# A change to a kernel

A Trainium2 kernel in raw Bass. Each change is traced through the code before it is run; then its result is given, and at the end why.

## The inputs

From the reference program:

~~~python
kernel_name = 'mk_macaron_d2_jaxref_r8_693ff9'
~~~

The reference program's inputs, by name, type and shape:

~~~text
L0_attn_hidden_states: float32 [4, 1024, 128]
L0_attn_in_proj_w: float32 [512, 128]
L0_attn_out_proj_w: float32 [128, 256]
L0_attn_conv_w_f: float32 [256, 4]
L0_attn_conv_b_f: float32 [256]
L0_attn_x_proj_w_f: float32 [40, 256]
L0_attn_dt_proj_w_f: float32 [256, 8]
L0_attn_dt_proj_b_f: float32 [256]
L0_attn_A_log_f: float32 [256, 16]
L0_attn_D_f: float32 [256]
L0_attn_conv_w_r: float32 [256, 4]
L0_attn_conv_b_r: float32 [256]
L0_attn_x_proj_w_r: float32 [40, 256]
L0_attn_dt_proj_w_r: float32 [256, 8]
L0_attn_dt_proj_b_r: float32 [256]
L0_attn_A_log_r: float32 [256, 16]
L0_attn_D_r: float32 [256]
L0_ffn_Wr1: float32 [128, 32]
L0_ffn_br1: float32 [32]
L0_ffn_Wr2: float32 [32, 8]
L0_ffn_br2: float32 [8]
L0_ffn_Ws1: float32 [128, 512]
L0_ffn_bs1: float32 [512]
L0_ffn_Ws2: float32 [512, 128]
L0_ffn_bs2: float32 [128]
L0_ffn_We1: float32 [8, 128, 512]
L0_ffn_be1: float32 [8, 512]
L0_ffn_We2: float32 [8, 512, 128]
L0_ffn_be2: float32 [8, 128]
L1_attn_w_in: float32 [384, 128]
L1_attn_b_in: float32 [384]
L1_attn_w_out: float32 [128, 128]
L1_attn_b_out: float32 [128]
L1_ffn_w1_w: float32 [512, 128]
L1_ffn_w1_s: float32 [512]
L1_ffn_w2_w: float32 [512, 128]
L1_ffn_w2_s: float32 [512]
L1_ffn_h1_w: float32 [512, 512]
L1_ffn_h1_s: float32 [512]
L1_ffn_h2_w: float32 [512, 512]
L1_ffn_h2_s: float32 [512]
L1_ffn_w3_w: float32 [128, 512]
L1_ffn_w3_s: float32 [128]
~~~

## The kernel

This version passes the check below. Parts that the changes do not touch are left out, as marked.

~~~python
from contextlib import ExitStack
import numpy as np
import concourse.bass as bass
from concourse import mybir
F32 = mybir.dt.float32
F32R = mybir.dt.float32r
ACT = mybir.ActivationFunctionType
ALU = mybir.AluOpType
AX = mybir.AxisListType.X
P = 128
NBATCH, SEQ = 4, 1024
TOKENS = NBATCH * SEQ
TILES = TOKENS // P
BLK = 512
# ... lines 15 to 17 left out
def wait(eng, sem, value):
    if not isinstance(value, int) or value > 0:
        eng.wait_ge(sem, value)
class Chain:
    def __init__(self, eng, sem, base=0):
        self.eng, self.sem, self.base, self.n = eng, sem, base, 0
    def step(self, ins):
        self.n += 1
        ins.then_inc(self.sem, 1)
        return ins
    def join(self):
        wait(self.eng, self.sem, self.base + self.n)
# ... lines 30 to 32 left out
    def sb(self, name, shape, dt=F32):
        return self.ctx.enter_context(self.nc.sbuf_tensor(f"{self.tag}_{name}", shape, dt))
    def ps(self, name, shape, dt=F32):
        return self.ctx.enter_context(self.nc.psum_tensor(f"{self.tag}_{name}", shape, dt))
    def sem(self, name):
        s = self.ctx.enter_context(self.nc.semaphore(f"{self.tag}_{name}"))
        self.sems.append(s)
        return s
# ... lines 41 to 46 left out
def norm_stats(nc, dve, chain, x_tile, stats, mv, spare):
# ... lines 48 to 50 left out
    chain.step(last)
    chain.join()
# ... lines 53 to 56 left out
def moe_ffn(nc, tag, x, ident, w):
    E = 8
# ... lines 59 to 61 left out
    with ExitStack() as ctx:
        ph = Phase(nc, ctx, tag)
        sb, sem = ph.sb, ph.sem
# ... lines 65 to 76 left out
        sels = sb("sels", [2 * E, E, P])
        sel = sb("sel", [2 * E, E, P], F32R)
# ... lines 79 to 109 left out
        s_pre = sem("pre")
# ... lines 111 to 133 left out
        with nc.Block() as block:
            @block.sync
            def _(sp):
                for dst, src in ((wr1s[:], w["wr1"]), (wr2[:], w["wr2"]), (br1[:], w["br1"]),
                                 (b1[:], w["b1"]), (bs2[:], w["bs2"]), (be2s[:], w["be2"]),
                                 (sels[:], w["route_sel"]), (rank[:], w["rank"])):
                    sp.dma_start(dst, src).then_inc(s_small, 16)
                for n, (kind, j) in enumerate(pieces):
                    if n >= NST:
                        sp.wait_ge(s_wsp, n - NST + 1)
                    src = (w["w1"], w["w2"])[kind][j]
                    sp.dma_start(wst[:, n % NST, :], src).then_inc(s_wst[n % NST], 16)
            @block.tensor
            def _(pe):
# ... lines 148 to 187 left out
                def bcast(b, e):
                    wait(pe, s_wbc, E * b + e)
                    pe.matmul(R[:], sel[:, e, :], wts[:], start=True, stop=True).then_inc(s_bc, 1)
# ... lines 191 to 232 left out
                pe.wait_ge(s_pre, 5)
# ... lines 234 to 245 left out
            def _(act):
# ... lines 247 to 289 left out
                act.wait_ge(s_pre, 5)
# ... lines 291 to 300 left out
            def _(dve):
# ... lines 302 to 306 left out
                def normalize(b):
                    wait(dve, s_rstd, b + 1)
                    wait(dve, s_xT, b)
                    for t in range(TPB):
                        last = dve.tensor_scalar(xn[:, t, :], x[:, bass.ds((b * TPB + t) * P, P)],
                                                 mv[:, t, 0:1], rstd[:, t:t + 1], ALU.subtract, ALU.mult)
                    last.then_inc(s_xn, 1)
                def split_x(b, par):
                    wait(dve, s_xh, b + 1)
                    dve.tensor_tensor(xl[:, par, :], T[:], xh[:, par, :].bitcast(F32), ALU.subtract)\
                       .then_inc(s_xl, 1)
                def gate(b, ch, n):
# ... lines 319 to 328 left out
                    if n == 0:
                        wait(dve, s_lg, b + 1)
                        ins = dve.tensor_copy(lg[:].rearrange("p t e -> p (t e)"), R[:, 0:TPB * E])
                        ch.step(ins)
                        return
                    ch.join()
                    if n == 1:
                        ins = dve.tensor_reduce(mx[:], lg[:], AX, ALU.max)
                    if n == 2:
                        dve.tensor_tensor(sh[:], lg[:], bc(mx), ALU.subtract).then_inc(s_sh, 1)
                        return
                    if n == 3:
                        wait(dve, s_ex, b + 1)
                        ins = dve.tensor_reduce(sm[:], ex[:], AX, ALU.add)
                    if n == 4:
                        ins = dve.reciprocal(rs[:], sm[:])
                    if n == 5:
                        ins = dve.tensor_tensor(gt[:], ex[:], bc(rs), ALU.mult)
                    if 6 <= n <= 10:
                        ins = first_of_equals(gt, top1, oh1, n - 6)
                    if n == 11:
                        ins = dve.scalar_tensor_tensor(gm[:], oh1[:], -2.0, gt[:], ALU.mult, ALU.add)
                    if 12 <= n <= 16:
                        ins = first_of_equals(gm, top2, oh2, n - 12)
                    if n == 17:
                        dve.tensor_tensor(dd[:], top2[:], top1[:], ALU.subtract).then_inc(s_dd, 1)
                        return
                    if n == 18:
                        wait(dve, s_tt, b + 1)
                        ins = dve.tensor_scalar(t1[:], tt[:], 1.0, None, ALU.add)
                    if n == 19:
                        ins = dve.reciprocal(wa[:], t1[:])
                    if n == 20:
                        ch.step(dve.tensor_tensor(wb[:], tt[:], wa[:], ALU.mult))
                        ins = dve.tensor_tensor(wtmp[:], oh1[:], bc(wa), ALU.mult)
                    if n == 21:
                        ins = dve.tensor_tensor(wsum[:], oh2[:], bc(wb), ALU.mult)
                    if n == 22:
                        ins = dve.tensor_tensor(wall[:], wsum[:], wtmp[:], ALU.add)
# ... lines 368 to 370 left out
                    if n == 24:
                        dve.tensor_tensor(w16[:, :, E:2 * E], wall[:], w16[:, :, 0:E], ALU.subtract)\
                           .then_inc(s_w, 1)
                        return
                    ch.step(ins)
                def update(b):
                    wait(dve, s_aT, b + 1)
                    xb = x[:, bass.ds(b * BLK, BLK)]
                    dve.scalar_tensor_tensor(xb, T[:], 0.5, xb, ALU.mult, ALU.add).then_inc(s_x, 1)
# ... lines 380 to 386 left out
                def total(b, par):
                    wait(dve, s_dn, JOBS * (b + 1))
                    wait(dve, s_acc, 7 * (b + 1))
                    dve.scalar_tensor_tensor(accf[:], Y[:, (par + E) % 2, :], bs2[:], acc[:],
                                             ALU.add, ALU.add).then_inc(s_yc, 1)
                def low(n):
                    kind, j = pieces[n]
                    dve.wait_ge(s_wsc, n + 1)
                    dve.tensor_tensor((w1l, w2l)[kind][:, j, :], wst[:, n % NST, :],
                                      (w1h, w2h)[kind][:, j, :].bitcast(F32), ALU.subtract).then_inc(s_wsp, 1)
                def run_block(b, par, first=False):
                    ch = Chain(dve, s_gch, GATED + CHAIN * b)
                    for j in range(JOBS):
                        q = (par + j) % 2
                        for k in range(KC):
# ... lines 402 to 404 left out
                            else:
                                wait(dve, s_raw, n + 1)
                                ch.step(dve.tensor_copy(hh[:, q, k, :], raw[:, k, :]))
                                ch.join()
                            if k == 0:
                                wait(dve, s_dn, JOBS * b + j - 1)
                            dve.tensor_tensor(hl[:, q, k, :], raw[:, k, :], hh[:, q, k, :].bitcast(F32),
                                              ALU.subtract).then_inc(s_hl, 1)
# ... lines 413 to 418 left out
                            for step in GATE.get((j, k), ()):
                                gate(b, ch, step)
# ... lines 421 to 440 left out
                dve.tensor_copy(wr1h[:], wr1s[:]).then_inc(s_pre, 1)
                dve.tensor_copy(be2h[:], be2s[:]).then_inc(s_pre, 1)
                dve.tensor_copy(sel[:], sels[:]).then_inc(s_pre, 1)
                dve.wait_ge(s_pre, 2)
                dve.tensor_tensor(wr1l[:], wr1s[:], wr1h[:].bitcast(F32), ALU.subtract).then_inc(s_pre, 1)
                dve.tensor_tensor(be2l[:], be2s[:], be2h[:].bitcast(F32), ALU.subtract).then_inc(s_pre, 1)
# ... lines 447 to 461 left out
            def _(pool):
                def rstd_of(b):
                    wait(pool, s_mv, b + 1)
                    pool.tensor_tensor(veps[:], mv[:, :, 1], eps[:], ALU.add).then_inc(s_ve, 1)
# ... lines 466 to 474 left out
                def run_block(b, par):
                    exp_second(b)
                    rstd_of(b + 1)
                    for e in range(1, E):
# ... lines 479 to 484 left out
                        pool.tensor_tensor(acc[:], src, prod[:, e % 2, :], ALU.add).then_inc(s_acc, 1)
# ... lines 486 to 498 left out
def ternary_ffn(nc, tag, x, ident, w):
# ... lines 500 to 503 left out
    with ExitStack() as ctx:
        ph = Phase(nc, ctx, tag)
        sb, sem = ph.sb, ph.sem
# ... lines 507 to 560 left out
        with nc.Block() as block:
            @block.sync
            def _(sp):
                sp.dma_start(scal[:], w["scales"]).then_inc(s_small, 16)
                for n in range(NW):
                    if n >= 4:
                        sp.wait_ge(s_wsp, n - 3)
                    sp.dma_start(wst[:, n % 4, :], w["w"][n]).then_inc(s_wst[n % 4], 16)
# ... lines 569 to 701 left out
            def _(dve):
                def norm(i, a, ch):
# ... lines 704 to 708 left out
                    for t in range(TPB):
                        last = dve.tensor_scalar(xn[:, t, :], x[:, bass.ds((b * TPB + t) * P, P)],
                                                 mv[:, t, 0:1], rstd[:, t:t + 1], ALU.subtract, ALU.mult)
                    last.then_inc(s_xn, 1)
                def split_x(i, a):
                    wait(dve, s_xh, 2 * i + a + 1)
                    dve.tensor_tensor(xl[:, a, :], T[:], xh[:, a, :].bitcast(F32), ALU.subtract)\
                       .then_inc(s_xl, 1)
                def split(n):
                    dve.wait_ge(s_wsc, n + 1)
                    dve.tensor_tensor(wl[:, n, :], wst[:, n % 4, :], wh[:, n, :].bitcast(F32), ALU.subtract)\
# ... lines 720 to 739 left out
                def low(i, s, a, k):
# ... lines 741 to 745 left out
                    dve.tensor_tensor(hl[:, a, s % 2, k, :], src[:, k, :], hh[:, a, s % 2, k, :].bitcast(F32),
                                      ALU.subtract).then_inc(s_hl, 1)
                def update(i, a):
                    wait(dve, s_aT, 2 * i + a + 1)
                    xb = x[:, bass.ds((2 * i + a) * BLK, BLK)]
                    dve.scalar_tensor_tensor(xb, T[:], 0.5, xb, ALU.mult, ALU.add).then_inc(s_x, 1)
# ... lines 752 to 777 left out
            def _(pool):
                def rstd_of(b):
                    wait(pool, s_mv, b + 1)
                    pool.tensor_tensor(veps[:], mv[:, :, 1], eps[:], ALU.add).then_inc(s_ve, 1)
                    wait(pool, s_ve, b + 1)
                    wait(pool, s_xn, b)
                    pool.tensor_tensor(rstd[:], veps[:], mhalf[:], ALU.pow).then_inc(s_rstd, 1)
                pool.memset(mhalf[:], -0.5).then_inc(s_cst, 1)
                pool.memset(eps[:], EPS).then_inc(s_cst, 1)
                pool.wait_ge(s_cst, 2)
                rstd_of(0)
                rstd_of(1)
                with pool.Fori(1, NPAIR + 1) as i:
                    rstd_of(2 * i)
                    rstd_of(2 * i + 1)
        ph.clear()
def mamba(nc, tag, x, ident, w):
    NS = 16
    DBC = 2 * 2 * NS
    DBL = DBC + 8
    HALF = 2
    NCH = SEQ // BLK
    TPS = SEQ // P
    PADW = 3
    PAIRS = NS * NCH
    UNITS = PAIRS * HALF
    TAPS = 4
# ... lines 805 to 811 stand in the diff
        uses = {}
        if d == 0 and stage in ("mid", "last", "tail"):
            uses.update({4: ("out", 0, 0), 6: ("out", 0, 1)})
        if d == 0 and stage in ("first", "mid", "last"):
            uses.update({8: ("z", 0, 0), 9: ("z", 0, 1), 10: ("z", 1, 0), 11: ("z", 1, 1)})
        if d == 1 and stage != "last":
            uses.update({1: ("T", 0, 0), 3: ("T", 0, 1), 5: ("x", 0, 0), 6: ("x", 0, 1),
                         7: ("x", 1, 0), 8: ("x", 1, 1)})
        if has_side(stage, d):
            uses.update({v: ("xproj", 0, c) for c, v in enumerate(XPROJ[d])})
            uses.update({v: ("dt", m % 2, m // 2) for m, v in enumerate(DTPROJ[d])})
        return uses
    def has_side(stage, d):
        return stage in ("first", "mid") or (stage, d) in (("pre", 1), ("last", 0))
    def has_scan(stage):
        return stage not in ("pre", "tail")
    HALVES = {"pre": [1], "first": [0, 1], "mid": [0, 1], "last": [0, 1], "tail": [0]}
    LIST = {st: [(d, v, u) for d in ds for v, u in sorted(uses_of(st, d).items())] for st, ds in HALVES.items()}
    COUNTED = {"O": lambda k: True, "D": lambda k: k in ("T", "out"), "A": lambda k: k not in ("T", "out")}
    def through(what, stage, i, d, v):
        n = lambda st: sum(COUNTED[what](u[0]) for _, _, u in LIST[st])
        base = 0
        if stage != "pre":
            base += n("pre")
        if stage in ("mid", "last", "tail"):
            base += n("first") + (i - 1) * n("mid")
        if stage == "tail":
            base += n("last") - n("mid")
        return base + sum(COUNTED[what](u[0]) for dd, vv, u in LIST[stage] if (dd, vv) <= (d, v))
    def all_halves(half, eng):
        half("pre", -1, 1)
        half("first", 0, 0)
        half("first", 0, 1)
        with eng.Fori(1, NBATCH - 1) as i:
            half("mid", i, 0)
            half("mid", i, 1)
        half("last", NBATCH - 1, 0)
        half("last", NBATCH - 1, 1)
        half("tail", NBATCH, 0)
    def side(i, d):
        return (i, 1, 2 * i + 1) if d == 0 else (i + 1, 0, 2 * (i + 1))
    with ExitStack() as ctx:
        ph = Phase(nc, ctx, tag)
        sb, sem = ph.sb, ph.sem
        wi = sb("wi", [P, 512])
        wih, wil = sb("wih", [P, 512], F32R), sb("wil", [P, 512], F32R)
        convw = sb("convw", [P, 2, HALF, 4])
        vecs = sb("vecs", [P, 3, 2, HALF])
        xpw = sb("xpw", [P, 2, HALF, DBL])
# ... lines 861 to 867 stand in the diff
        veps, rstd = sb("veps", [P, TILES]), sb("rstd", [P, TILES])
        xn = sb("xn", [P, TPS, P])
        xh, xl = sb("xh", [P, SEQ], F32R), sb("xl", [P, SEQ], F32R)
        xpad = sb("xpad", [P, HALF, SEQ + 2 * PADW])
        zs = sb("zs", [P, HALF, SEQ])
        xs = sb("xs", [P, 2, HALF, SEQ])
        dbl = sb("dbl", [DBL, SEQ])
        bcs = sb("bcs", [DBC, 2, SEQ], F32R)
        dt, u = sb("dt", [P, 2, HALF, SEQ]), sb("u", [P, 2, HALF, SEQ])
        RING = 4
        dA, bx = sb("dA", [P, RING, BLK]), sb("bx", [P, RING, BLK])
        H, hc = sb("H", [P, RING, BLK]), sb("hc", [P, RING, BLK])
        cb = sb("cb", [P, RING, BLK])
        ab, ee, ln, uu = (sb(n, [P, BLK]) for n in ("ab", "ee", "ln", "uu"))
        co, rl = sb("co", [P, BLK]), sb("rl", [P, 2, BLK])
        ys = sb("ys", [P, HALF, NCH, BLK])
        Y = ph.ps("Y", [P, 4, BLK])
        Bp = ph.ps("Bp", [P, 2, BLK])
        Cp = ph.ps("Cp", [P, BLK])
        O = ph.ps("O", [P, BLK])
        s_ld, s_sel = sem("ld"), sem("sel")
        s_cst, s_aexp, s_pre = sem("cst"), sem("aexp"), sem("pre")
        s_mv, s_ve, s_rstd = sem("mv"), sem("ve"), sem("rstd")
        s_gch = sem("gch")
        s_xn, s_xh = sem("xn"), sem("xh")
        s_O, s_Od, s_Oa = sem("O"), sem("Od"), sem("Oa")
# ... lines 894 to 899 stand in the diff
        s_hc, s_y = sem("hc"), sem("y")
        s_ye, s_g = sem("ye"), sem("g")
# ... lines 902 to 908 stand in the diff
            return slice(c * BLK, (c + 1) * BLK)
        with nc.Block() as block:
            @block.sync
# ... lines 912 to 921 stand in the diff
                    n, c, _ = units[d][2 * q]
                    Q = (2 * i + d) * PAIRS + q
                    if q == 0:
                        wait(pe, s_bcs, 2 * i + d + 1)
                    wait(pe, s_bx, 2 * (Q - 1))
                    pe.matmul(Bp[:, q % 2, :], sel[:, n, :], bcs[:, d, chunk(c)], start=True, stop=True)\
                      .then_inc(s_B, 1)
                    wait(pe, s_cb, Q)
                    pe.matmul(Cp[:], sel[:, NS + n, :], bcs[:, d, chunk(c)], start=True, stop=True)\
                      .then_inc(s_C, 1)
                def o_use(stage, i, d, v, use):
                    kind, part, c = use
                    ii, e, k = side(i, d)
                    wait(pe, s_Od, through("D", stage, i, d, v - 1))
                    wait(pe, s_Oa, through("A", stage, i, d, v - 1))
                    if kind == "T":
                        wait(pe, s_xn, ii + 1)
                        for t in range(TPB):
                            mm = pe.transpose(O[:, t * P:(t + 1) * P], xn[:, TPB * c + t, :], ident[:])
                    elif kind in ("x", "z"):
                        f = slice(part * P + (256 if kind == "z" else 0), (part + 1) * P + (256 if kind == "z" else 0))
                        pe.matmul(O[:], wih[:, f], xh[:, chunk(c)], start=True, stop=False)
                        pe.matmul(O[:], wil[:, f], xh[:, chunk(c)], start=False, stop=False)
                        mm = pe.matmul(O[:], wih[:, f], xl[:, chunk(c)], start=False, stop=True)
                    elif kind == "xproj":
                        wait(pe, s_xs, k + 1)
                        for h in range(HALF):
                            mm = pe.matmul(O[0:DBL, :], xpw[:, e, h, :], xs[:, e, h, chunk(c)],
                                           start=h == 0, stop=h == 1)
                    elif kind == "dt":
                        mm = pe.matmul(O[:], dtw[:, e, part, :], dbl[:, chunk(c)], start=True, stop=True)
                    else:
                        wait(pe, s_g, 4 * (i - 1) + 2 * c + 2)
                        for t in range(TPB):
                            for h in range(HALF):
                                mm = pe.matmul(O[:, t * P:(t + 1) * P], ys[:, h, c, t * P:(t + 1) * P],
                                               wo[:, h, :], start=h == 0, stop=h == 1)
                    mm.then_inc(s_O, 1)
                def add_y(i, d, v):
                    for h in range(HALF):
                        g = 2 * v + h
                        n, c, _ = units[d][g]
                        wait(pe, s_hc, (2 * i + d) * UNITS + g + 1)
                        if d == 0 and n == 0:
                            wait(pe, s_ye, 4 * (i - 1) + 2 * c + h + 1)
                        pe.matmul(Y[:, 2 * c + h, :], ident[:], hc[:, g % RING, :],
# ... lines 968 to 973 stand in the diff
                    for v in range(PAIRS):
                        if has_scan(stage):
                            if v + 2 < PAIRS:
                                rows(i, d, v + 2)
                        if v in uses:
                            o_use(stage, i, d, v, uses[v])
                        if has_scan(stage) and v:
# ... lines 981 to 987 stand in the diff
                nc.scalar.preload_act_table_set("natural_log_exp_and_others")
                act.wait_ge(s_ld, 16 * len(LOADS))
                act.activation(aneg[:], alog[:], ACT.Exp).then_inc(s_aexp, 1)
                act.activation(wih[:], wi[:], ACT.Copy).then_inc(s_aexp, 1)
                act.wait_ge(s_cst, 3)
                def o_read(stage, i, d, v, use):
                    kind, part, c = use
                    ii, e, k = side(i, d)
                    if kind == "out":
                        return
                    wait(act, s_O, through("O", stage, i, d, v))
                    if kind == "T":
                        act.activation(xh[:, chunk(c)], O[:], ACT.Copy).then_inc(s_xh, 1)
                    elif kind == "x":
                        act.activation(xpad[:, part, PADW + c * BLK:PADW + (c + 1) * BLK], O[:], ACT.Copy)\
                           .then_inc(s_Oa, 1)
                    elif kind == "z":
                        act.activation(zs[:, part, chunk(c)], O[:], ACT.Copy).then_inc(s_Oa, 1)
                    elif kind == "xproj":
                        wait(act, s_bcs, k)
                        act.activation(dbl[:, chunk(c)], O[0:DBL, :], ACT.Copy).then_inc(s_Oa, 1)
                    else:
                        m = 2 * c + part
                        b = vecs[:, 1, e, part:part + 1]
                        act.activation(ab[:], O[:], ACT.Abs, bias=b).then_inc(s_ab, 1)
                        wait(act, s_dt, 4 * k + m - 1)
                        act.activation(rl[:, m % 2, :], O[:], ACT.Relu, bias=b).then_inc(s_Oa, 1)
                def softplus(i, d, use):
                    kind, part, c = use
                    ii, e, k = side(i, d)
                    m = 2 * c + part
                    wait(act, s_ab, 4 * k + m + 1)
                    wait(act, s_dt, 4 * k + m)
                    act.activation(ee[:], ab[:], ACT.Exp, scale=-1.0).then_inc(s_ee, 1)
                    wait(act, s_ee, 4 * k + m + 1)
                    act.activation(uu[:], ee[:], ACT.Identity, bias=one[:])
                    act.activation(ln[:], ee[:], ACT.Ln, bias=one[:]).then_inc(s_ln, 1)
                def silus(i, d):
# ... lines 1026 to 1028 left out
                    for h in range(HALF):
# ... lines 1030 to 1038 left out
                def half(stage, i, d):
                    uses = uses_of(stage, d)
                    for v in range(PAIRS):
                        if has_scan(stage):
                            for g in (2 * v, 2 * v + 1):
                                n, c, h = units[d][g]
                                J = 2 * i + d
                                G, Q = J * UNITS + g, J * PAIRS + v
# ... lines 1047 to 1049 left out
                                    act.activation(cb[:, v % RING, :], Cp[:], ACT.Copy).then_inc(s_cb, 1)
                                if g == 0:
                                    wait(act, s_dt, 4 * (J + 1))
                                wait(act, s_scan, G - RING + 1)
                                act.activation(dA[:, g % RING, :], dt[:, d, h, chunk(c)], ACT.Exp,
                                               scale=aneg[:, d, h, n:n + 1]).then_inc(s_dA, 1)
                        if v - 2 in uses:
                            o_read(stage, i, d, v - 2, uses[v - 2])
                        if v - 3 in uses and uses[v - 3][0] == "dt":
                            softplus(i, d, uses[v - 3])
                        if v == SILU[d] and has_side(stage, d):
                            silus(i, d)
                all_halves(half, act)
            @block.vector
            def _(dve):
                dve.wait_ge(s_cst, 3)
                ch = Chain(dve, s_gch)
                for t in range(TILES):
                    last = dve.bn_stats(stats[:, t, :], x[:, t * P:(t + 1) * P])
                ch.step(last)
                ch.join()
                for t in range(TILES):
# ... lines 1072 to 1084 stand in the diff
                                                 mv[:, bass.ds(ii * TPS + t, 1), 0:1].rearrange("p a b -> p (a b)"),
                                                 rstd[:, bass.ds(ii * TPS + t, 1)], ALU.subtract, ALU.mult)
                    last.then_inc(s_xn, 1)
                def conv(i, d, n, ch):
                    ii, e, k = side(i, d)
                    s, h = n // HALF, n % HALF
                    if n == 0:
                        wait(dve, s_Oa, through("A", *x_last(i, d)))
                    off = PADW - s if e == 0 else PADW + s
                    src = xpad[:, h, off:off + SEQ]
                    tap = convw[:, e, h, TAPS - 1 - s:TAPS - s]
                    if s == 0:
                        ins = dve.tensor_scalar(xs[:, e, h, :], src, tap, None, ALU.mult)
                    else:
                        ch.join()
                        ins = dve.scalar_tensor_tensor(xs[:, e, h, :], src, tap, xs[:, e, h, :], ALU.mult, ALU.add)
                    if n < HALF * TAPS - 1:
                        ch.step(ins)
                    else:
                        ins.then_inc(s_cv, 1)
                def x_last(i, d):
                    if isinstance(i, int):
                        if i <= 0:
                            return ("pre", -1, 1, 8) if (i, d) in ((-1, 1), (0, 0)) else ("first", 0, 1, 8)
                        return "mid", i - 1, 1, 8
                    return ("mid", i, 1, 8) if d == 1 else ("mid", i, -1, 0)
                def split_rows(stage, i, d, ch):
                    ii, e, k = side(i, d)
                    wait(dve, s_Oa, through("A", stage, i, d, XPROJ[d][1]))
                    ch.step(dve.tensor_copy(bcs[:, e, :], dbl[0:DBC, :]))
                    ch.join()
                    dve.tensor_tensor(bcs[32:64, e, :], dbl[32:64, :], bcs[32:64, e, :].bitcast(F32), ALU.subtract)\
                       .then_inc(s_bcs, 1)
                def softplus(i, d, use, ch):
                    kind, part, c = use
                    ii, e, k = side(i, d)
                    m = 2 * c + part
# ... lines 1122 to 1130 stand in the diff
                        ch.step(dve.tensor_scalar(ys[:, h, c, :], xs[:, 0, h, chunk(c)], vecs[:, 2, 0, h:h + 1],
                                                  None, ALU.mult))
                    else:
                        ch.join()
                        ch.step(dve.scalar_tensor_tensor(ys[:, h, c, :], xs[:, 1, h, chunk(c)],
                                                         vecs[:, 2, 1, h:h + 1], ys[:, h, c, :],
                                                         ALU.mult, ALU.add))
                def gate(i):
                    wait(dve, s_y, (2 * i + 2) * UNITS)
                    wait(dve, s_gch, 1 + CH_SIDE + (CH_SIDE + CH_SKIP) * (2 * i + 2)
                         - (CH_SIDE if i is NBATCH - 1 else 0))
                    for k in range(4):
                        c, h = k // 2, k % 2
                        dve.tensor_tensor(ys[:, h, c, :], ys[:, h, c, :], Y[:, 2 * c + h, :], ALU.add)\
                           .then_inc(s_ye, 1)
                    wait(dve, s_zs, i + 1)
                    for k in range(4):
                        c, h = k // 2, k % 2
                        wait(dve, s_ye, 4 * i + k + 1)
                        dve.tensor_tensor(ys[:, h, c, :], ys[:, h, c, :], zs[:, h, chunk(c)], ALU.mult)\
                           .then_inc(s_g, 1)
                def half(stage, i, d):
                    uses = uses_of(stage, d)
                    J = 2 * i + d
                    ch = Chain(dve, s_gch, 1 if stage == "pre" else 1 + CH_SIDE + (CH_SIDE + CH_SKIP) * J)
                    for v in range(PAIRS):
                        if v == 0 and d == 1 and has_side(stage, d):
                            normalize(i + 1)
                        if has_scan(stage):
                            for g in (2 * v, 2 * v + 1):
                                n, c, h = units[d][g]
                                wait(dve, s_B, J * PAIRS + v + 1)
                                if g == 0:
                                    wait(dve, s_u, 4 * (J + 1))
                                dve.tensor_tensor(bx[:, g % RING, :], u[:, d, h, chunk(c)], Bp[:, v % 2, :],
                                                  ALU.mult).then_inc(s_bx, 1)
                                if g:
                                    scan(J, d, g - 1)
                            if v == PAIRS - 1:
                                scan(J, d, UNITS - 1)
                        if v == GATE and d == 0 and stage != "first":
                            gate(i - 1)
                        if has_side(stage, d):
                            if CONV[d] <= v < CONV[d] + HALF * TAPS:
                                conv(i, d, v - CONV[d], ch)
                            if v == XPROJ[d][1] + 2:
                                split_rows(stage, i, d, ch)
                            if v - 3 in uses and uses[v - 3][0] == "dt":
                                softplus(i, d, uses[v - 3], ch)
                        if has_scan(stage) and SKIP[d] <= v < SKIP[d] + 4:
                            skip(d, v - SKIP[d], ch)
                        if v - 2 in uses and uses[v - 2][0] == "T":
                            c = uses[v - 2][2]
                            wait(dve, s_xh, 2 * (i + 1) + c + 1)
                            dve.tensor_tensor(xl[:, chunk(c)], O[:], xh[:, chunk(c)].bitcast(F32), ALU.subtract)\
                               .then_inc(s_Od, 1)
                        if v - 2 in uses and uses[v - 2][0] == "out":
                            c = uses[v - 2][2]
                            wait(dve, s_O, through("O", stage, i, d, v - 2))
                            xb = x[:, bass.ds((i - 1) * SEQ + c * BLK, BLK)]
                            dve.tensor_tensor(xb, xb, O[:], ALU.add).then_inc(s_Od, 1)
                def scan(J, d, g):
                    n, c, h = units[d][g]
                    G = J * UNITS + g
                    wait(dve, s_dA, G + 1)
                    wait(dve, s_bx, G + 1)
                    wait(dve, s_hc, G - RING + 1)
                    s = g % RING
                    if c == (0 if d == 0 else NCH - 1):
                        init = 0.0
                    else:
                        wait(dve, s_scan, G - 1)
                        prev = (g - 2) % RING
                        init = H[:, prev, BLK - 1:BLK] if d == 0 else H[:, prev, 0:1]
                    if d == 0:
                        dve.tensor_tensor_scan(H[:, s, :], dA[:, s, :], bx[:, s, :], init, ALU.mult, ALU.add)\
                           .then_inc(s_scan, 1)
                    else:
                        dve.tensor_tensor_scan(H[:, s, ::-1], dA[:, s, ::-1], bx[:, s, ::-1], init,
                                               ALU.mult, ALU.add).then_inc(s_scan, 1)
                all_halves(half, dve)
            @block.gpsimd
            def _(pool):
                pool.memset(mhalf[:], -0.5).then_inc(s_cst, 1)
                pool.memset(one[:], 1.0).then_inc(s_cst, 1)
                pool.memset(xpad[:], 0.0).then_inc(s_cst, 1)
                pool.wait_ge(s_cst, 3)
                pool.wait_ge(s_mv, 1)
                pool.tensor_scalar(veps[:], mv[:, :, 1], EPS, None, ALU.add).then_inc(s_ve, 1)
                pool.wait_ge(s_ve, 1)
                pool.tensor_tensor(rstd[:], veps[:], mhalf[:], ALU.pow).then_inc(s_rstd, 1)
                def half(stage, i, d):
                    uses = uses_of(stage, d)
                    ii, e, k = side(i, d)
                    J = 2 * i + d
                    for v in range(PAIRS):
                        if has_scan(stage):
                            for g in (2 * v, 2 * v + 1):
                                G = J * UNITS + g
                                wait(pool, s_scan, G + 1)
                                wait(pool, s_cb, J * PAIRS + v + 1)
                                wait(pool, s_y, G - RING + 1)
                                pool.tensor_tensor(hc[:, g % RING, :], H[:, g % RING, :], cb[:, v % RING, :],
# ... lines 1234 to 1239 stand in the diff
                all_halves(half, pool)
        ph.clear()
def attention(nc, tag, x, ident, w):
    GROUPS, GH = 4, 4
    HD = 8
    ROWS = P // GH
    NCH, TPS = SEQ // BLK, SEQ // P
    VW = HD + 1
    GV = 2 * GH * VW
    PR = 2 * GH
    SU = [(t, c, j) for t, c in ((3, 0), (2, 0), (0, 0), (1, 0), (4, 0), (5, 0), (5, 1), (6, 0), (4, 1), (6, 1),
                                 (7, 0), (7, 1)) for j in range(GH)]
    STEPS = [(c, kt) for c in range(NCH) for kt in range(TPB * (c + 1))]
    NS, NT = len(SU), len(STEPS)
    SPS = NS // NT
    DIAG = [v for v, (c, kt) in enumerate(STEPS) if kt >= TPB * c]
    def slot_uses(stage, g):
        if stage == "tail":
            return {3: ("norm", -1, 3, 1), 4: ("oT", -1, 0, 0), 5: ("oT", -1, 0, 1),
                    6: ("O", -1, 0, 0), 7: ("O", -1, 0, 1)}
        uses = {}
# ... lines 1261 to 1275 left out
        if stage in ("mid", "last"):
# ... lines 1277 to 1280 left out
        if stage in ("first", "mid") and g == 1:
# ... lines 1282 to 1287 left out
        uses = slot_uses(stage, g)
# ... lines 1289 to 1292 left out
    def total(w, stage, keep=lambda g, v: True):
# ... lines 1294 to 1319 left out
        return stage not in ("pre", "tail")
# ... lines 1321 to 1332 left out
    with ExitStack() as ctx:
        ph = Phase(nc, ctx, tag)
        sb, sem = ph.sb, ph.sem
# ... lines 1336 to 1367 left out
        s_ld, s_cst, s_wh, s_pre = sem("ld"), sem("cst"), sem("wh"), sem("pre")
# ... lines 1369 to 1373 left out
        s_S, s_max = sem("S"), sem("max")
        s_mx, s_sp = sem("mx"), sem("sp")
# ... lines 1376 to 1380 left out
        def chunk(c):
            return slice(c * BLK, (c + 1) * BLK)
# ... lines 1383 to 1386 left out
        with nc.Block() as block:
            @block.sync
            def _(sp):
                for dst, src in LOADS:
                    sp.dma_start(dst, src).then_inc(s_ld, 16)
            @block.tensor
            def _(pe):
# ... lines 1394 to 1397 left out
                def max_unit(G, g, s):
                    t, c, j = SU[s]
                    n = G * NS + s
# ... lines 1401 to 1434 left out
                def m_use(stage, i, g, v, use):
# ... lines 1436 to 1453 left out
                    elif kind in ("Q", "K"):
                        k = n if kind == "Q" else GROUPS + n
                        mm = passes(M[:], wh[:, k, :], wl[:, k, :], xh[:, chunk(c)], xl[:, chunk(c)])
# ... lines 1457 to 1484 left out
                pe.wait_ge(s_pre, 3)
                all_slots(slot, pe)
            @block.scalar
            def _(act):
# ... lines 1489 to 1491 left out
                act.wait_ge(s_pre, 4)
# ... lines 1493 to 1507 left out
                def m_read(stage, i, g, v, use, j):
# ... lines 1509 to 1520 left out
                    if kind in ("xT", "oT") and j == 0:
                        wait(act, s_M, through("M", stage, i, g, v))
                        if kind == "xT":
                            act.activation(xh[:, chunk(c)], M[:], ACT.Copy).then_inc(s_xh, 1)
                        else:
                            act.activation(oT[:, c, :], M[:], ACT.Copy).then_inc(s_Ma, 1)
                def queries(i, use, j):
# ... lines 1528 to 1531 left out
                    last = act.activation(Q[head(j), n * GH + j, chunk(c)], stk[head(j), c, :], ACT.Copy)
# ... lines 1533 to 1551 left out
            def _(dve):
# ... lines 1553 to 1556 left out
                ch.step(last)
                ch.join()
# ... lines 1559 to 1563 left out
                dve.tensor_copy(mneg[:], mask[:]).then_inc(s_pre, 1)
                dve.wait_ge(s_wh, 2)
                dve.tensor_tensor(wl[:], wst[:], wh[:].bitcast(F32), ALU.subtract).then_inc(s_pre, 1)
                dve.tensor_tensor(wvl[:], wvs[:], wvh[:].bitcast(F32), ALU.subtract).then_inc(s_pre, 1)
                dve.memset(Q[:].bitcast(F32), 0.0).then_inc(s_pre, 1)
                dve.wait_ge(s_cst, 4)
                dve.wait_ge(s_rstd, 1)
                def max_unit(G, g, s):
                    t, c, j = SU[s]
                    n = G * NS + s
# ... lines 1574 to 1580 left out
                def both_chunks(G, g, t):
                    n = max(s for s in range(NS) if SU[s][0] == t)
                    wait(dve, s_max, G * NS + n + 1)
                    dve.tensor_tensor(mx[:, g % 2, t, :], mx[:, g % 2, t, :], mx0[:, t - TPB, :], ALU.max)\
                       .then_inc(s_mx, 1)
                def m_read(stage, i, g, v, use, ch, j):
# ... lines 1587 to 1592 left out
                    if kind == "xT" and j == 0:
                        wait(dve, s_xh, 2 * (i + rel) + c + 1)
                        last = dve.tensor_tensor(xl[:, chunk(c)], M[:], xh[:, chunk(c)].bitcast(F32), ALU.subtract)
                    if kind == "max":
                        q = Q[head(j), n * GH + j, chunk(c)]
                        ins = dve.tensor_tensor(q, q.bitcast(F32), M[head(j), :], ALU.add)
                        if j == GH - 1:
                            last = ins
                    if kind == "norm":
                        m4 = M[:].rearrange("p (t j r) -> p t j r", t=TPB, j=GH)
                        if j == 0:
                            ch.step(dve.reciprocal(rs[:], m4[:, :, :, HD]))
                        if j == 1:
                            ch.join()
# ... lines 1607 to 1610 left out
                    if kind == "V" and j == 0:
                        last = dve.tensor_tensor(V[:, TPB * c:TPB * (c + 1), n * 2 * GH:(n + 1) * 2 * GH, 0:VW],
                                                 M[:, 0:TPB * GV].rearrange("p (t h e) -> p t h e", t=TPB, e=VW),
                                                 vb[:, n * GV:(n + 1) * GV].rearrange("p (h e) -> p h e", e=VW)
                                                 .unsqueeze(1).broadcast_to((P, TPB, 2 * GH, VW)), ALU.add)
                    if kind == "O":
                        xb = x[:, bass.ds((i + rel) * SEQ + c * BLK, BLK)]
                        if j == 0:
                            ch.step(dve.tensor_tensor(att[:].rearrange("p (t f) -> p t f", t=TPB),
                                                      M[:].rearrange("p (t f) -> p t f", t=TPB),
                                                      bo[:].unsqueeze(1).broadcast_to((P, TPB, P)), ALU.add))
                        if j == 1:
                            ch.join()
                            ch.step(dve.scalar_tensor_tensor(pos[:], att[:], 0.0, xb, ALU.max, ALU.add))
                        if j == 2:
                            ch.join()
                            last = dve.scalar_tensor_tensor(xb, att[:], 0.0, pos[:], ALU.min, ALU.add)
                    if last is not None:
                        last.then_inc(s_Md, 1)
                def stack(stage, i, g, v, use):
# ... lines 1631 to 1637 left out
                    else:
                        out = K[:, n, chunk(c)]
                    dve.scalar_tensor_tensor(out, qh[:, m % 2, :].bitcast(F32), low[:, k:k + 1],
                                             qf[:, m % 2, :], ALU.mult, ALU.add).then_inc(s_st, 1)
                def normalize(i):
                    for t in range(TPS):
                        last = dve.tensor_scalar(xn[:, t, :], x[:, bass.ds((i * TPS + t) * P, P)],
                                                 mv[:, bass.ds(i * TPS + t, 1), 0:1].rearrange("p a b -> p (a b)"),
                                                 rstd[:, bass.ds(i * TPS + t, 1)], ALU.subtract, ALU.mult)
# ... lines 1647 to 1672 left out
            def _(pool):
# ... lines 1674 to 1679 left out
                pool.tensor_scalar(veps[:], mv[:, :, 1], EPS, None, ALU.add).then_inc(s_ve, 1)
                pool.wait_ge(s_ve, 1)
                pool.tensor_tensor(rstd[:], veps[:], mhalf[:], ALU.pow).then_inc(s_rstd, 1)
                def split_max(stage, i, slot, G, g, c):
                    if c == 0:
                        wait(pool, s_max, G * NS + TPB * GH)
# ... lines 1686 to 1691 left out
                    pool.tensor_tensor(mxh[:, c, :, :], src, zero[:], ALU.add).then_inc(s_pch, 1)
                    wait(pool, s_pch, 2 * G + c + 1)
                    high = mxh[:, c, :, :].bitcast(F32)
                    pool.tensor_tensor(m4[:, :, :, 3 * HD], zero[:], high, ALU.subtract)
                    pool.tensor_tensor(m4[:, :, :, 3 * HD + 1], high, src, ALU.subtract).then_inc(s_sp, 1)
                def mask_step(i, g, v):
                    wait(pool, s_exp, ((i * GROUPS + g) * NT + v + 1) * GH)
                    pool.tensor_tensor(spare[:, DIAG.index(v) % 4:DIAG.index(v) % 4 + 1], zero[:, 0, 0:1], zero[:, 0, 0:1],
                                       ALU.add)
# ... lines 1701 to 1716 left out
def macaron_program(nc, hidden, identity, out, moe, mam, tern, att):
    PAD = 2 * TPB
    with ExitStack() as ctx:
# ... lines 1720 to 1724 left out
        with nc.Block() as block:
            @block.sync
            def _(sp):
                sp.dma_start(x_tiles, hidden.rearrange("b (t p) c -> p (b t) c", p=P)).then_inc(s_load, 16)
                sp.dma_start(ident[:], identity).then_inc(s_load, 16)
                sp.wait_ge(s_load, 32)
# ... lines 1731 to 1739 left out
        with nc.Block() as block:
            @block.sync
            def _(sp):
                sp.dma_start(out.rearrange("b (t p) c -> p (b t) c", p=P), x_tiles).then_inc(s_store, 16)
                sp.wait_ge(s_store, 16)
def stacked(a, parts):
    return a.reshape(parts, P, *a.shape[1:]).swapaxes(0, 1)
def moe_layout(inp):
    g = lambda n: inp["L0_ffn_" + n]
    E, H, HID = g("be2").shape[0], g("Wr1").shape[1], g("Ws1").shape[1]
    wr1, wr2, br1 = np.zeros((P, P), np.float32), np.zeros((P, E), np.float32), np.zeros((P, 1), np.float32)
    wr1[:, :H] = g("Wr1")
    wr2[:H] = g("Wr2")
    wr2[H] = g("br2")
    br1[:H, 0] = g("br1")
    br1[H] = 1
    b1 = np.concatenate([g("be1"), g("bs1")[None]])
    w2 = np.concatenate([g("We2"), g("Ws2")[None]])
    sel = np.zeros((2, E, E, P), np.float32)
    for e in range(E):
        sel[:, e, e] = 1
    return {
# ... lines 1762 to 1767 left out
        "route_sel": sel.reshape(2 * E, E, P),
        "rank": np.broadcast_to(E - np.arange(E, dtype=np.float32), (P, TPB, E)),
    }
def mamba_layout(inp):
# ... lines 1772 to 1779 left out
    sel = np.zeros((2, 2 * ns, 2 * ns, P), np.float32)
    for n in range(2 * ns):
        sel[:, n, n] = 1
    halves = lambda a: a.reshape(2, 2, P, -1).transpose(2, 0, 1, 3)
    return {
# ... lines 1785 to 1791 left out
        "bc_sel": sel.reshape(dbc, 2 * ns, P),
# ... lines 1793 to 1801 left out
def attention_layout(inp):
# ... lines 1803 to 1809 left out
    for kind in range(2):
        w = w_in[kind * P:(kind + 1) * P].T.reshape(P, GROUPS, GH, HD)
        b = b_in[kind * P:(kind + 1) * P].reshape(GROUPS, GH, HD)
        for part in range(3):
            wqk[:, kind, :, :, part * HD:(part + 1) * HD] = w
            bqk[kind, :, :, part * HD:(part + 1) * HD] = b
# ... lines 1816 to 1837 left out
        return nc.dram_tensor(name, a.shape, mybir.dt.from_np(a.dtype), kind="ExternalInput").ap()
# ... lines 1839 to 1846 left out
~~~

## The check

Each version is built for the chip and then run in the instruction-level simulator with its race detector on. The run must end, and the outputs must be finite and agree with the reference within bounds. A version can fail by a data race, a semaphore race, a deadlock, NaN or inf, wrong values, a read of memory that it has not written, or a refusal by the build. The simulator fills memory that was never written with NaN and refuses most reads of bytes that still belong to an earlier tile. The race detector takes semaphore waits and drains, with what follows from them, as order. Queue order serves between TensorE's matmuls and transposes, except in the row-tile case below; on another engine it does not order a compute instruction's write after an earlier compute instruction's read, whatever the distance. It also counts as data races, when nothing orders them, two engines on one PSUM bank and 32-partition quadrant, reads included; two matmuls from different row tiles of one tiling mode into one bank and quadrant; and two Pool instructions in which different Q7 cores both read or both write the same 16 partitions, the cores being counted from each operand's start partition. A wait on an engine's compute instruction covers its earlier compute instructions. Most reads of SBUF or PSUM bytes last written under another tensor's name are refused, padding included.

## Change 1, to the kernel above

~~~diff
--- before.py
+++ after.py
@@ -805,7 +805,7 @@
     CONV = {0: 0, 1: 10}
     SILU = {0: 14, 1: 19}
     XPROJ = {0: (15, 16), 1: (20, 21)}
-    DTPROJ = {0: (18, 20, 22, 24), 1: (22, 24, 26, 28)}
+    DTPROJ = {0: (18, 20, 22, 24), 1: (22, 24, 26, 27)}
     SKIP = {0: 27, 1: 17}
     GATE = 1
     def uses_of(stage, d):
@@ -861,7 +861,6 @@
         dtw = sb("dtw", [DBL, 2, HALF, P])
         alog, aneg = sb("alog", [P, 2, HALF, NS]), sb("aneg", [P, 2, HALF, NS])
         wo = sb("wo", [P, HALF, P])
-        sels = sb("sels", [DBC, 4, P])
         sel = sb("sel", [DBC, 2 * NS, P], F32R)
         mhalf, one = sb("mhalf", [P, TILES]), sb("one", [P, 1])
         stats, mv = sb("stats", [P, TILES, 6]), sb("mv", [P, TILES, 2])
@@ -894,6 +893,7 @@
         s_cv, s_xs, s_zs = sem("cv"), sem("xs"), sem("zs")
         s_bcs = sem("bcs")
         s_ab, s_rl, s_ee, s_ln = sem("ab"), sem("rl"), sem("ee"), sem("ln")
+        s_sr = sem("sr")
         s_dt, s_u = sem("dt"), sem("u")
         s_B, s_C, s_cb = sem("B"), sem("C"), sem("cb")
         s_dA, s_bx, s_scan = sem("dA"), sem("bx"), sem("scan")
@@ -902,7 +902,7 @@
         LOADS = ((wi[:], w["in_proj"]), (convw[:], w["conv_w"]), (vecs[:], w["vecs"]),
                  (xpw[:], w["x_proj"]), (dtw[:], w["dt_proj"]), (alog[:], w["A_log"]),
                  (wo[:], w["out_proj"]))
-        NSEL = 2 * NS // 4
+        sels = [t[0:DBC, :, :].rearrange("p a (n c) -> p (a n) c", c=P) for t in (H, hc)]
         units = {d: [(n, c, h) for n in range(NS) for c in (range(NCH) if d == 0 else range(NCH - 1, -1, -1))
                      for h in range(HALF)] for d in range(2)}
         def chunk(c):
@@ -912,10 +912,8 @@
             def _(sp):
                 for dst, src in LOADS:
                     sp.dma_start(dst, src).then_inc(s_ld, 16)
-                for k in range(NSEL):
-                    if k:
-                        sp.wait_ge(s_pre, k)
-                    sp.dma_start(sels[:], w["bc_sel"][:, 4 * k:4 * k + 4, :]).then_inc(s_sel, 16)
+                for k in range(2):
+                    sp.dma_start(sels[k], w["bc_sel"][:, NS * k:NS * (k + 1), :]).then_inc(s_sel, 16)
             @block.tensor
             def _(pe):
                 def rows(i, d, q):
@@ -968,6 +966,8 @@
                                   start=d == 0 and n == 0, stop=d == 1 and n == NS - 1).then_inc(s_y, 1)
                 def half(stage, i, d):
                     uses = uses_of(stage, d)
+                    if (stage, d) == ("first", 0):
+                        pe.wait_ge(s_pre, 4)
                     if has_scan(stage):
                         rows(i, d, 0)
                         rows(i, d, 1)
@@ -981,7 +981,7 @@
                             add_y(i, d, v - 1)
                     if has_scan(stage):
                         add_y(i, d, PAIRS - 1)
-                pe.wait_ge(s_pre, NSEL + 2)
+                pe.wait_ge(s_pre, 2)
                 all_halves(half, pe)
             @block.scalar
             def _(act):
@@ -1072,13 +1072,13 @@
                     last = dve.bn_aggr(mv[:, t, :], stats[:, t, :])
                 last.then_inc(s_mv, 1)
                 dve.wait_ge(s_aexp, 2)
-                for k in range(NSEL):
-                    dve.wait_ge(s_sel, 16 * (k + 1))
-                    dve.tensor_copy(sel[:, 4 * k:4 * k + 4, :], sels[:]).then_inc(s_pre, 1)
                 dve.tensor_scalar(aneg[:], aneg[:], -1.0, None, ALU.mult).then_inc(s_pre, 1)
                 dve.tensor_tensor(wil[:], wi[:], wih[:].bitcast(F32), ALU.subtract).then_inc(s_pre, 1)
+                dve.wait_ge(s_sel, 32)
+                for k in range(2):
+                    dve.tensor_copy(sel[:, NS * k:NS * (k + 1), :], sels[k]).then_inc(s_pre, 1)
                 dve.wait_ge(s_rstd, 1)
-                CH_SIDE, CH_SKIP = HALF * TAPS - 1 + 1 + 4 * 2, 4
+                CH_SIDE, CH_SKIP = HALF * TAPS - 1 + 1 + 4, 4
                 def normalize(ii):
                     for t in range(TPS):
                         last = dve.tensor_scalar(xn[:, t, :], x[:, bass.ds((ii * TPS + t) * P, P)],
@@ -1122,9 +1122,8 @@
                     wait(dve, s_ln, 4 * k + m + 1)
                     ch.step(dve.scalar_tensor_tensor(co[:], uu[:], 1.0, ee[:], ALU.subtract, ALU.subtract))
                     ch.join()
-                    ch.step(dve.tensor_tensor(co[:], ln[:], co[:], ALU.subtract))
-                    ch.join()
-                    dve.tensor_tensor(dt[:, e, part, chunk(c)], co[:], rl[:, m % 2, :], ALU.add).then_inc(s_dt, 1)
+                    wait(dve, s_sr, 4 * k + m + 1)
+                    dve.tensor_tensor(dt[:, e, part, chunk(c)], rl[:, m % 2, :], co[:], ALU.subtract).then_inc(s_dt, 1)
                 def skip(d, n, ch):
                     h, c = n % 2, n // 2
                     if d == 0:
@@ -1234,6 +1233,11 @@
                                                    ALU.mult).then_inc(s_hc, 1)
                         if v - 3 in uses and uses[v - 3][0] == "dt":
                             kind, part, c = uses[v - 3]
+                            m = 2 * c + part
+                            wait(pool, s_ln, 4 * k + m + 1)
+                            pool.tensor_tensor(rl[:, m % 2, :], rl[:, m % 2, :], ln[:], ALU.add).then_inc(s_sr, 1)
+                        if v - 4 in uses and uses[v - 4][0] == "dt":
+                            kind, part, c = uses[v - 4]
                             wait(pool, s_dt, 4 * k + 2 * c + part + 1)
                             pool.tensor_tensor(u[:, e, part, chunk(c)], dt[:, e, part, chunk(c)],
                                                xs[:, e, part, chunk(c)], ALU.mult).then_inc(s_u, 1)
~~~

### Trace

1. The hunks, in order.
 - `DTPROJ[1]` ends in 27 instead of 28, which moves the last dt use of PSUM tile `O` and its readers.
 - The SBUF tensor `sels` goes.
 - Semaphore `s_sr` is added.
 - `sels` becomes two views of `H` and `hc`, partitions 0 to 63.
 - The sync queue issues two DMAs without `s_pre` waits.
 - PE waits `s_pre` 4 before half ("first", 0) and `s_pre` 2 at the start.
 - DVE does two `sel` copies after `aneg` and `wil`. `CH_SIDE` loses 4.
 - DVE softplus drops one chain step, waits `s_sr`, and computes `dt = rl - co`.
 - Pool adds `ln` to `rl` at `v - 3`, and computes `u` at `v - 4`.

2. Views. `H` is [128, 4, 512]. Splitting 512 into 4 x 128 and merging with the 4 ring slots gives [64, 16, 128], contiguous, and `bc_sel[:, 16k:16k+16, :]` has the same shape. The copy writes `sel[:, 16k:16k+16, :]`, so k = 0, 1 fills all 32 rows. The two DMAs share `s_sel`, but the only wait is for 32, the full total. The Trainium skill's DMA page says that only a full count shows that data has landed, which holds here.

3. Is `H` overwritten while a copy reads it? The copies are `s_pre` increments 3 and 4. PE takes `pe.wait_ge(s_pre, 4)` before `rows(0, 0, 0)`. DVE waits `s_B` from those rows before `bx`, and the first `scan` comes later still, so the write to `H` is ordered after the read. Pool writes `hc` after `s_scan`, which follows. Names agree too, since the views belong to `H` and `hc`. This closes.

4. Does "pre" need `sel`? Its uses are T, x, xproj and dt; `rows` runs only under `has_scan`. `s_pre` 2 covers `aneg` and `wil`, because DVE increments in queue order. This closes.

5. Chain count. conv steps 7 times (n = 0 to 6), split_rows once, softplus now once for each of 4 uses: 7 + 1 + 4 = 12. `CH_SIDE = 8 - 1 + 1 + 4` = 12. The arithmetic also holds: dt = relu + ln - ((uu - 1) - ee), formerly (ln - co) + relu.

6. Pool's `rl` add. It waits `s_ln`, which covers the earlier Relu on the same engine. DVE reads `rl` after `s_sr`. The next Relu into the slot waits `s_dt` 4k+m-1, the dt of m-2. `ln` is rewritten only after softplus waits `s_dt` 4k+m. All operands are SBUF, legal for Pool. The last `u` lands at v = 27 + 4 = 31, the final trip of `range(32)`; this explains the move to 27.

7. Spacing of the dt uses at 26 and 27, in half ("pre", -1, 1), where side gives k = 0. Scalar runs `o_read` for `v - 2`, then softplus for `v - 3`.
 - v = 28: `o_read` of m = 2 writes `ab`, increments `s_ab` to 3, and Relu frees `O`.
 - v = 29: `o_read` of m = 3 comes first. It waits `s_O`, writes `ab` by Abs (`s_ab` to 4), waits `s_dt` 2, and issues Relu. Only then does softplus of m = 2 run.
 `ab` is one buffer, `[P, BLK]`. Formerly the uses were 26 and 28: reads at 28 and 30, softplus of m = 2 at 29, between them.

8. Is the Abs of m = 3 ordered before the Exp of m = 2? The softplus waits are `wait(act, s_ab, 4 * k + m + 1)`, which is 3, and `wait(act, s_dt, 4 * k + m)`, which is 2. Value 3 was reached by the Abs of m = 2. `s_dt` 2 was reached by the dt of m = 1. Neither follows from the Abs of m = 3. The Relu between them is not a wait. So `act.activation(ee[:], ab[:], ACT.Exp, scale=-1.0)` reads `ab` with nothing ordering it against the newest write. The Trainium skill's VectorE page warns that a same-engine read after a write is not safe by queue order, and its example includes a ScalarE accumulator output. This is a data race. Whenever Abs does finish first, Exp takes the |z| of m = 3, so the dt of m = 2 is wrong as well.

9. Can "pre" reach that point? PE's m = 3 matmul waits `s_Oa` from v = 28 on Scalar, which needs only `s_dt` 1. Scalar at v = 29 needs `s_dt` 2, from DVE at v = 27, which needs Pool's `s_sr` 2 at Pool v = 27. No scan runs in "pre", so none of these block. The racing pair executes.

10. The new DVE wait in a scan stage: does Pool still deliver `s_sr`? Take ("first", 0, 0), dt use 18, handled at v = 21 on both engines; k = 1. DVE at v = 21 does bx 42, scan 41, bx 43, scan 42, then softplus, waiting `s_sr` 5. Pool at v = 21 first does g = 42 and 43, with `wait(pool, s_scan, G + 1)` = 44. Only scans 0 to 42 are issued, 43 in all. Scan 43 is issued by DVE at v = 22, g = 44, behind the `s_sr` wait. Pool's add stands after its hc loop. DVE waits for Pool and Pool for DVE: a deadlock.

11. The moved use in the scan trips repeats step 8's order, since `DTPROJ[1]` serves "first" and "mid" too, but step 10 stops the run before they are reached.

12. Weighing. Two faults are certain on any schedule: the unordered read of `ab` in "pre" and the cycle between Pool and DVE in "first". "pre" runs to completion before the cycle matters, and the detector runs with the simulation, so the race on `ab` is met first. Were the same-engine pair to go unflagged, the deadlock would be the result. The forecast is a data race on `ab`, between Scalar's Abs for m = 3 and its Exp for m = 2.

Verdict before the run: it fails with a data race (chance of passing: 2 in 100).

### Result

The version failed with a data race.

~~~text
RaceCondition: Single-core race (core 0)
READ(a0_ab) without proper synchronization with prior op WRITE(a0_ab) which is Activation instruction #637, but this READ is only synchronized with Activation instructions through #636.
Prior Instruction I-7079 : ACT Activation wait:S[a0_O]>=12 out=[dt.float32@a0_ab_set:[[512, 128], [1, 512]]] in=[dt.float32@a0_O_set:[[512, 128], [1, 512]], dt.float32@a0_vecs_set+5:[[12, 128], [1, 1]], 1, 0] func=ActivationFunctionType.Abs  update:S[a0_ab]++1
Current Instruction I-7084 : ACT Activation wait:S[a0_dt]>=2 out=[dt.float32@a0_ee_set:[[512, 128], [1, 512]]] in=[dt.float32@a0_ab_set:[[512, 128], [1, 512]], 0, -1, 0] func=ActivationFunctionType.Exp  update:S[a0_ee]++1
~~~

## Trying a fix

Step 8 found it: write I-7079 is the Abs of m = 3 and read I-7084 the Exp of m = 2, whose `s_dt` wait of 2 leaves Activation #637 uncovered. Softplus must precede that read of `O`. Step 10's cycle needs Pool's add before its `hc` loop.

~~~diff
--- before.py
+++ after.py
@@ -1054,8 +1054,8 @@
                                 act.activation(dA[:, g % RING, :], dt[:, d, h, chunk(c)], ACT.Exp,
                                                scale=aneg[:, d, h, n:n + 1]).then_inc(s_dA, 1)
+                        if v - 3 in uses and uses[v - 3][0] == "dt":
+                            softplus(i, d, uses[v - 3])
                         if v - 2 in uses:
                             o_read(stage, i, d, v - 2, uses[v - 2])
-                        if v - 3 in uses and uses[v - 3][0] == "dt":
-                            softplus(i, d, uses[v - 3])
                         if v == SILU[d] and has_side(stage, d):
                             silus(i, d)
@@ -1224,4 +1224,9 @@
                     J = 2 * i + d
                     for v in range(PAIRS):
+                        if v - 3 in uses and uses[v - 3][0] == "dt":
+                            kind, part, c = uses[v - 3]
+                            m = 2 * c + part
+                            wait(pool, s_ln, 4 * k + m + 1)
+                            pool.tensor_tensor(rl[:, m % 2, :], rl[:, m % 2, :], ln[:], ALU.add).then_inc(s_sr, 1)
                         if has_scan(stage):
                             for g in (2 * v, 2 * v + 1):
@@ -1232,9 +1237,4 @@
                                 pool.tensor_tensor(hc[:, g % RING, :], H[:, g % RING, :], cb[:, v % RING, :],
                                                    ALU.mult).then_inc(s_hc, 1)
-                        if v - 3 in uses and uses[v - 3][0] == "dt":
-                            kind, part, c = uses[v - 3]
-                            m = 2 * c + part
-                            wait(pool, s_ln, 4 * k + m + 1)
-                            pool.tensor_tensor(rl[:, m % 2, :], rl[:, m % 2, :], ln[:], ALU.add).then_inc(s_sr, 1)
                         if v - 4 in uses and uses[v - 4][0] == "dt":
                             kind, part, c = uses[v - 4]
~~~

At v = 29 the Exp of m = 2 now runs first, and its `s_ee` wait orders the next Abs after that read. Pool's add at v = 21 follows only `hc` 41, whose scan DVE issues before its `s_sr` wait, so the cycle opens. Counts and buffers are unchanged. The remaining risk is a cycle through left-out Scalar waits before `cb`, which likely concern older ring slots. A pass is expected. Chance of passing: 88 in 100.

The patched version passed the check.

The run confirms the patched kernel on both counts; it was not run on a chip. Running `softplus` first cures the race, and Pool's add ahead of `hc` breaks step 10's cycle, but no run tested either move alone. Scalar's read of `O` for m = 3 now follows the softplus of m = 2, and in a scan half the two `hc` products of such a trip come after Pool's wait on `s_ln`. The forecast guessed at the left-out Scalar waits.

## Why change 1 failed

The rule is the check's: on ScalarE queue order does not serve, so a semaphore wait or a drain, or what follows from them, must order a read after the write. Use 28 protected `ab` before the change: the `softplus` of m = 2 ran between the two `o_read` calls, and its `s_ee` wait ordered the Exp before the next Abs. A chip would be harmed (not run): the Trainium skill's PSUM page makes the ScalarE queue strict FIFO, so m = 2 would take m = 3's values, or a mix.

The trace in hindsight. Steps 7 and 8 decided it, and the message shows exactly their pair. The result settles the doubt in step 12 over whether the same-engine pair would be flagged, and confirms step 9, that the pair is reached in "pre". The deadlock of step 10 recounts correctly, but no run shows it, since the race stopped the first run. The patched version ran to its end with Pool's add moved, so it does not have it.

To carry over. When a software-pipelined schedule table is tightened, list per trip which item each stage handles, and check that a single-buffered tile is read before the next item's write, and that a wait or a drain, or what follows from them, orders the two. When work moves to another engine, check also that its place in that engine's queue follows nothing that waits for work which the engine now waiting on it issues only after that wait.
